# A change to a kernel

A Trainium2 kernel in raw Bass. Each change is traced through the code before it is run; then its result is given, and at the end why.

## The inputs

The reference program's inputs, by name, type and shape:

~~~text
L0_attn_hidden_states: float32 [16, 256, 128]
L0_attn_Wq: float32 [128, 128]
L0_attn_bq: float32 [128]
L0_attn_Wk: float32 [128, 128]
L0_attn_bk: float32 [128]
L0_attn_Wv: float32 [128, 128]
L0_attn_bv: float32 [128]
L0_attn_W1: float32 [128, 128]
L0_attn_b1: float32 [128]
L0_attn_W2: float32 [128, 16]
L0_attn_b2: float32 [16]
L0_ffn_router_w: float32 [32, 128]
L0_ffn_router_bias: float32 [32]
L0_ffn_gate_w: float32 [32, 128, 128]
L0_ffn_up_w: float32 [32, 128, 128]
L0_ffn_down_w: float32 [32, 128, 128]
L0_ffn_sgate_w: float32 [512, 128]
L0_ffn_sup_w: float32 [512, 128]
L0_ffn_sdown_w: float32 [128, 512]
L1_attn_ln1_g: float32 [128]
L1_attn_ln1_b: float32 [128]
L1_attn_ln2_g: float32 [128]
L1_attn_ln2_b: float32 [128]
L1_attn_time_decay: float32 [128]
L1_attn_time_first: float32 [128]
L1_attn_time_mix_k: float32 [128]
L1_attn_time_mix_v: float32 [128]
L1_attn_time_mix_r: float32 [128]
L1_attn_att_Wk: float32 [128, 128]
L1_attn_att_Wv: float32 [128, 128]
L1_attn_att_Wr: float32 [128, 128]
L1_attn_att_Wo: float32 [128, 128]
L1_attn_cm_k: float32 [128]
L1_attn_cm_r: float32 [128]
L1_attn_ffn_Wk: float32 [512, 128]
L1_attn_ffn_Wr: float32 [128, 128]
L1_attn_ffn_Wv: float32 [128, 512]
L1_ffn_shared_w1: float32 [512, 128]
L1_ffn_shared_w2: float32 [128, 512]
L1_ffn_experts_w1: float32 [8, 512, 128]
L1_ffn_experts_w2: float32 [8, 128, 512]
L1_ffn_gate_w: float32 [8, 128]
~~~

## The kernel

This version passes the check below. Parts that the changes do not touch are left out, as marked.

~~~python
import itertools
from contextlib import ExitStack
import numpy as np
import concourse.bass as bass
from concourse import mybir
F32 = mybir.dt.float32
F32R = mybir.dt.float32r
BF16 = mybir.dt.bfloat16
I32 = mybir.dt.int32
ALU = mybir.AluOpType
ACT = mybir.ActivationFunctionType
AX = mybir.AxisListType
P = 128
NB, T = 16, 256
TILES = NB * T // P
GROUPS = 8
TPG = TILES // GROUPS
# ... lines 18 to 20 left out
N = TILES * P
# ... lines 22 to 44 left out
def pipelined(eng, n, step):
    assert n % 2 == 0
    step(0, 0)
    with eng.Fori(0, n // 2 - 1) as i2:
# ... lines 49 to 54 left out
def groups(eng, group):
    group(0, True)
    with eng.Fori(1, GROUPS) as g:
# ... lines 58 to 64 left out
class Chain:
    def __init__(self, eng, sem, base=0):
        self.eng, self.sem, self.base, self.n = eng, sem, base, 0
# ... lines 68 to 70 left out
    def wait(self):
        self.eng.wait_ge(self.sem, FROM + self.base + self.n)
# ... lines 73 to 75 left out
def build(nc, a, out):
    top = ExitStack()
    with top:
# ... lines 79 to 90 left out
        def plain_semaphore(name):
# ... lines 92 to 105 left out
        h_tok = keep("h_tok", N)
# ... lines 107 to 196 left out
        with ExitStack() as s:
            x_loaded = [semaphore("x_loaded") for _ in range(XPARTS)]
            made = semaphore("constants_made")
            with nc.Block() as block:
                @block.sync
                def _(sp):
                    per = NB // XPARTS
                    for i in range(XPARTS):
                        sp.dma_start(x_tok[:, i * per * T:(i + 1) * per * T].rearrange("p (b u c) -> p b u c", u=TPB, c=P),
# ... lines 206 to 226 left out
def attention0(nc, a, env):
    x_tok, y_tok, h_tok = env["x_tok"], env["y_tok"], env["h_tok"]
    ident, ones = env["ident"], env["ones"]
    phase = ExitStack()
    with phase:
# ... lines 232 to 243 left out
        with ExitStack() as s:
            def tb(name, cols, dt=F32, rows=P):
                return s.enter_context(nc.sbuf_tensor(name, [rows, cols], dt))
            sem = lambda n: env["semaphore"](n)
# ... lines 248 to 256 left out
            rows_fm = {"q": h_tok, "k": y_tok}
# ... lines 258 to 277 left out
            with nc.Block() as block:
                @block.sync
                def _(sp):
                    for n in w:
                        sp.dma_start(w[n][:, :], a[n]).then_inc(weights, 16)
                    for n in b:
                        sp.dma_start(b[n][:, :], a[n]).then_inc(weights, 16)
                    for i, n in enumerate("qk"):
                        sp.dma_start(w_qk[:, i * P:(i + 1) * P], a["W" + n]).then_inc(weights, 16)
                        sp.dma_start(b_qk[:, i * P:(i + 1) * P],
                                     a["b" + n].rearrange("c o -> o c").partition_broadcast(P)).then_inc(weights, 16)
                    sp.wait_ge(cleared, FROM + 4)
                    for r in range(2):
                        sp.dma_start(w2[:, r * HR:r * HR + HEADS], a["W2"]).then_inc(weights, 16)
                        sp.dma_start(b2[r * HR:r * HR + HEADS, :], a["b2"]).then_inc(weights, 16)
                    for rows, done in zip(env["sorted_rows"], env["rows_cleared"]):
                        for x in rows:
                            sp.dma_start(x.rearrange("(p n) c -> p n c", p=P),
# ... lines 296 to 305 left out
                def _(pe):
                    env["transposes"](pe, h_tok, ps[6:8], rows_ready, fm_ps, fm_sb, range(GPH))
                    pe.wait_ge(weights, FROM + WLOADS * 16)
                    hf = h_fm[:, :].rearrange("p (b t l) -> p l b t", t=HI, l=LO)
                    for half in range(2):
# ... lines 311 to 322 left out
                        if not half:
                            env["transposes"](pe, h_tok, ps[6:8], rows_ready, fm_ps, fm_sb, range(GPH, GROUPS))
# ... lines 325 to 395 left out
                def _(dve):
# ... lines 397 to 414 left out
                    def normed(g):
                        for t in range(g * TPG, (g + 1) * TPG):
                            last = nc.vector.tensor_scalar(h_tok[:, t * P:(t + 1) * P], x_tok[:, t * P:(t + 1) * P],
# ... lines 418 to 490 left out
            sem = lambda n: env["semaphore"](n)
# ... lines 492 to 745 left out
                        signs = quad >= QS // 2
                        if quad == 0:
                            pe.wait_ge(masks_dve, FROM + (b_ + 1) * (QS // 2))
                            pe.wait_ge(vals_ready, FROM + b_ + 1)
                            pe.wait_ge(sums_out, FROM + b_)
                        if quad == QS // 2:
                            pe.wait_ge(masks_act, FROM + (b_ + 1) * (QS // 2))
                            for ic in range(TPB):
                                for j in range(TPB):
                                    vo = (j * HEADS + HALF) * HV
                                    nc.tensor.matmul(pso[ic * 2 + 1][:, 0:HALF * HV], ones_bf[:, :],
                                                     vals[parity][:, vo:vo + HALF * HV], start=(j == 0), stop=False,
                                                     skip_group_check=True)
                        for h in range(HQ):
                            head = quad * HQ + h
                            o = (head % HALF) * HV
                            for ic in range(TPB):
                                for j in range(TPB):
                                    vo = (j * HEADS + head) * HV
                                    last = nc.tensor.matmul(
                                        pso[ic * 2 + head // HALF][:, o:o + HV],
                                        mask[parity][quad][j][:, h * T + ic * P:h * T + ic * P + P],
                                        vals[parity][:, vo:vo + HV], start=(j == 0 and not signs),
                                        stop=(j == TPB - 1), skip_group_check=True)
                        last.then_inc(masked, 1)
                    def step(b_, parity):
                        now, before = not is_at(b_, NB), not is_at(b_, 0)
                        if now:
                            spread_q(b_, 0)
                        if before:
                            mask_values(b_ - 1, 1 - parity, 0)
                            mask_values(b_ - 1, 1 - parity, 1)
                        if now:
                            spread_q(b_, 2)
                        if before:
                            mask_values(b_ - 1, 1 - parity, 2)
                            mask_values(b_ - 1, 1 - parity, 3)
                        if now:
                            spread_q(b_, 1)
                            spread_q(b_, 3)
                    pipelined(pe, NB, step)
WE0, WE1 = 3 * P, 2 * CH1 * P
BIG = float(2 ** 30)
def routed(nc, a, env, layer):
    x_tok, y_tok, h_tok, ident = (env[n] for n in ("x_tok", "y_tok", "h_tok", "ident"))
    stats, mean, rstd, spread = (env[n] for n in ("stats", "mean", "rstd", "spread"))
    gated = layer == 0
    E, K, SH, WE = ((E0, K0, SH0, WE0), (E1, K1, CH1, WE1))[layer]
    pre = f"e{layer}_"
    LW = E + 8
    NP, PT, GPP = 2, TILES // 2, GROUPS // 2
    PE_COLS = PT * E
    JT = -(-(K * PT + E - 1) // TPG) * TPG
    JQ = JT // TPG
    QUADS = NP * JQ
# ... lines 801 to 806 stand in the diff
    assert ROWS == (ROWS0, ROWS1)[layer]
    ys = [nc.dram_tensor(f"{pre}ys{i}", (ROWS, P), F32, kind="Internal").ap() for i in range(1 if gated else NP)]
    if gated:
        assert ROWS == ROWS0
        ys.append(env["ys0"])
    OVER = NP - 1 if gated else NP
    with ExitStack() as s:
        def tb(name, cols, dt=F32, rows=P):
            return s.enter_context(nc.sbuf_tensor(pre + name, [rows, cols], dt))
        def bank(name, n=1):
            return s.enter_context(nc.psum_tensor(pre + "ps_" + name, [P, n * GW], F32))
        sem = lambda n: env["semaphore"](pre + n)
        plain = lambda n: env["plain_semaphore"](pre + n)
        SPLIT = (("sgate0", SH * P), ("sup0", SH * P)) if gated else (("sw1", SH * P),)
        w_hi = {n: tb(n + "_hi", c, F32R) for n, c in SPLIT}
        w_lo = {n: tb(n + "_lo", c, F32R) for n, c in SPLIT}
        w_down = tb("w_down", SH * P)
        w_all = tb("w_all", E * WE)
        router, bias = tb("router", E), tb("bias", E) if gated else None
        if gated:
            scale_y, shift_y, shift_x = tb("scale_y", TILES), tb("shift_y", TILES), tb("shift_x", TILES)
        else:
            scale_y, shift_y, shift_x = env["scale_y1"], env["shift_y1"], env["shift_x1"]
        ADDED, SCALED, NORMED = (0, 0, 0) if gated else (GPP, 2, 2)
        logits, left = tb("logits", PT * LW), tb("left", PT * LW)
        best, chosen, total = tb("best", PT * 8), tb("chosen", PT * 8), tb("total", PT)
        mask = tb("mask", PE_COLS, BF16)
        later, ones_bf = tb("later", P, BF16), tb("ones_bf", P, BF16)
        flow, one_row = tb("flow", PE_COLS), tb("one_row", E)
        count, padded, ends, base = (tb(n, E) for n in ("count", "padded", "ends", "base"))
        upto = tb("upto", PE_COLS)
        tile_start, below, owner = tb("tile_start", 1), tb("below", E), tb("owner", 1)
        gates, places = tb("gates", TILES * E), tb("places", TILES * E)
        place8 = tb("place8", TILES * 8)
        rows_of = env["rows_of0"] if gated else tb("rows_of", TILES * K, I32)
        tile_cols = tb("tile_cols", NP * JT, I32, rows=1)
        pick, weight = tb("pick", PE_COLS), env["weight0"] if gated else tb("weight", K * TILES)
        hidden, h_turned = ([tb(f"{n}{i}", GW) for i in range(2)] for n in ("hidden", "h_turned"))
        silu = [tb(f"silu{i}", GW) for i in range(2)] if gated else None
        x_rows = [tb(f"x_rows{i}", GW) for i in range(XB)]
        w_stage = x_rows[:len(SPLIT)]
        OWN = 4 if gated else GROUPS
        h_hi, h_lo = ([tb(f"{n}{i}", GW, F32R) for i in range(OWN)] for n in ("h_hi", "h_lo"))
        h_fm = [tb(f"h_fm{i}", GW) for i in range(OWN)]
        with ExitStack() as lent:
            def early(name, dt=F32):
                return [lent.enter_context(nc.sbuf_tensor(f"{pre}{name}{g}", [P, GW], dt)) for g in range(OWN, GROUPS)]
            h_hi, h_lo, h_fm = h_hi + early("h_hi", F32R), h_lo + early("h_lo", F32R), h_fm + early("h_fm")
        y_rows = [tb(f"y_rows{i}", GW) for i in range(YB)]
        got = [tb(f"got{i}", K * P) for i in range(GB)]
        x_turned = [tb(f"x_turned{i}", GW) for i in range(2)]
        L = logits[:, :].rearrange("p (t e) -> p t e", e=LW)
        R = left[:, :].rearrange("p (t e) -> p t e", e=LW)
        B = best[:, :].rearrange("p (t e) -> p t e", e=8)
        C = chosen[:, :].rearrange("p (t e) -> p t e", e=8)
        M = mask[:, :].rearrange("p (t e) -> p t e", e=E)
        G = gates[:, :].rearrange("p (t e) -> p t e", e=E)
        PL = places[:, :].rearrange("p (t e) -> p t e", e=E)
        P8 = place8[:, :].rearrange("p (t e) -> p t e", e=8)
        if gated:
            ps_gu = [bank(f"gu{i}", 2) for i in range(2)]
            ps_x = [bank(f"x{i}") for i in range(2)]
            ps_h, ps_y = bank("h"), bank("y")
            ps_t, ps_l, ps_count, ps_sum = ps_x[0], ps_x[1], ps_h, [ps_y]
        else:
            ps_up, ps_hh, ps_yy = ([bank(f"{n}{i}") for i in range(2)] for n in ("up", "h", "y"))
            ps_x, ps_l = [bank("x")], bank("l")
            ps_t, ps_count, ps_sum = ps_x[0], ps_hh[0], ps_yy
        small, big, staged = map(sem, ("small", "big", "staged"))
        hi_made, lo_made, constants = map(sem, ("hi_made", "lo_made", "constants"))
        y_scaled, y_normed, x_added, x_scaled = map(sem, ("y_scaled", "y_normed", "x_added", "x_scaled"))
        stats_own, root_own, hi_sb, table_read = map(sem, ("stats_own", "root_own", "hi_sb", "table_read"))
        h_ready, fm_ps, fm_sb, lo_sb, logit_ps, logit_sb = map(
            sem, ("h_ready", "fm_ps", "fm_sb", "lo_sb", "logit_ps", "logit_sb"))
        shifted, exped, mask_ready, counted, summed, ranked, placed, owner_ready, owner_ps = map(
# ... lines 882 to 888 stand in the diff
        x_ps, x_sb, first_ps, t_silu, t_hidden, h_ps, h_sb, y_ps, y_sb = map(
            sem, ("x_ps", "x_sb", "first_ps", "t_silu", "t_hidden", "h_ps", "h_sb", "y_ps", "y_sb"))
        combined, own = sem("combined"), sem("own")
        c_loaded = sem("c_loaded") if gated else None
        normed, x_ready = sem("normed"), sem("x_ready")
        x_stats_done = sem("x_stats_done") if gated else sem("out_stored")
        def tile(x, t):
# ... lines 896 to 901 stand in the diff
                sp.dma_start(router[:, :], a["router" if gated else "gate_w1"]).then_inc(small, 16)
                if gated:
                    sp.dma_start(bias[:, :], a["router_bias"].partition_broadcast(P)).then_inc(small, 16)
                for i, (n, c) in enumerate(SPLIT):
                    sp.dma_start(w_stage[i][:, :], a[n]).then_inc(staged, 16)
                sp.dma_start(w_down[:, :], a["sdown0" if gated else "sw2"]).then_inc(big, 16)
                WC = E // 4 * WE
                for i in range(4):
                    sp.dma_start(w_all[:, i * WC:(i + 1) * WC],
                                 a["w0" if gated else "w1"][:, i * WC:(i + 1) * WC]).then_inc(big, 16)
                if gated:
                    for n in RWKV_IN:
                        sp.dma_start(env["c_in"][n][:, :], a[n]).then_inc(c_loaded, 16)
                sp.wait_ge(lo_made, FROM + len(SPLIT))
                for n in range(QUADS + LAG):
# ... lines 917 to 924 stand in the diff
                                     xs[part][q * GW:(q + 1) * GW].rearrange("(t p) c -> p t c", p=P)).then_inc(
                                         loaded[n % XB], 16)
                    if n >= LAG:
                        m = n - LAG
                        sp.wait_ge(y_sb, FROM + m + 1)
                        sp.dma_start(ys[m // JQ][m % JQ * GW:(m % JQ + 1) * GW].rearrange("(t p) c -> p t c", p=P),
                                     y_rows[m % YB][:, :].rearrange("p (t c) -> p t c", c=P)).then_inc(stored[m % YB], 16)
                if not gated:
                    for g in range(GROUPS):
                        sp.wait_ge(x_ready, FROM + g + 1)
                        sp.dma_start(env["out"][g * BPG:(g + 1) * BPG].rearrange("b (u p) c -> p b u c", p=P),
                                     group(x_tok, g).rearrange("p (b u c) -> p b u c", u=TPB, c=P)).then_inc(
                                         x_stats_done, 16)
                    sp.wait_ge(x_stats_done, FROM + 16 * GROUPS)
                else:
                    for i in range(YB):
                        sp.wait_ge(stored[i], FROM + 16 * ((QUADS - 1 - i) // YB + 1))
                    sp.wait_ge(c_loaded, FROM + 16 * len(RWKV_IN))
            @block.gpsimd
            def _(pool):
                nc.gpsimd.memset(ones_bf[:, :], 1.0).then_inc(constants, 1)
                nc.gpsimd.memset(later[:, :], -1.0).then_inc(constants, 1)
                nc.gpsimd.memset(one_row[:, :], 1.0).then_inc(constants, 1)
                flow3 = flow[:, :].rearrange("p (e t) -> p e t", t=PT)
                nc.gpsimd.memset(flow3[:, :, 0:1], 0.0).then_inc(constants, 1)
                nc.gpsimd.memset(flow3[:, :, 1:PT], 1.0).then_inc(constants, 1)
                nc.gpsimd.iota(tile_start[:, 0:1], pattern=[[P * P, 1]], base=0, channel_multiplier=P,
                               allow_small_or_imprecise_dtypes=True).then_inc(constants, 1)
                pool.wait_ge(constants, FROM + 6)
                nc.gpsimd.affine_select(out=later[:, :], in_=later[:, :], compare_op=ALU.is_ge, fill=0.0, base=0,
                                        pattern=[[-1, P]], channel_multiplier=1).then_inc(constants, 1)
                for i, (n, c) in enumerate(SPLIT):
                    pool.wait_ge(staged, FROM + 16 * len(SPLIT))
                    nc.gpsimd.tensor_copy(w_hi[n][:, :], w_stage[i][:, :]).then_inc(hi_made, 1)
                    pool.wait_ge(hi_made, FROM + i + 1)
                    nc.gpsimd.tensor_tensor(w_lo[n][:, :], w_stage[i][:, :], w_hi[n][:, :].bitcast(F32),
                                            ALU.subtract).then_inc(lo_made, 1)
                if gated:
                    env["renew_semaphores"](pool)
                pool.wait_ge(cleared, 16 * NP)
                for part in range(NP):
                    pool.wait_ge(placed, FROM + part + 1)
                    for t in range(part * PT, (part + 1) * PT):
# ... lines 968 to 976 stand in the diff
                        pool.wait_ge(stored[i], FROM + 16 * ((last - 1 - i) // YB + 1))
                    for t in range(part * PT, (part + 1) * PT):
                        if t >= GB:
                            pool.wait_ge(combined, FROM + t - GB + 1)
                        for k in range(K):
                            nc.gpsimd.indirect_dma_start(
                                out=got[t % GB][:, k * P:(k + 1) * P], out_offset=None, in_=ys[part],
                                in_offset=bass.IndirectOffsetOnAxis(ap=rows_of[:, t * K + k:t * K + k + 1], axis=0),
                                bounds_check=ROWS - 1).then_inc(gathered[t % GB], 16)
            @block.tensor
            def _(pe):
                def turn(g):
                    if g >= NORMED:
                        pe.wait_ge(h_ready, FROM + g + 1 - NORMED)
                    pe.wait_ge(fm_sb, FROM + g)
                    for t in range(TPG):
                        last = nc.tensor.transpose(ps_t[:, t * P:(t + 1) * P], tile(h_tok, g * TPG + t), ident[:, :])
                    last.then_inc(fm_ps, 1)
                def route(g):
                    if g == 0:
                        pe.wait_ge(small, FROM + (32 if gated else 16))
                    pe.wait_ge(fm_sb, FROM + g + 1)
                    i = g % GPP
                    if i == 0 and g:
                        pe.wait_ge(owner_ps, FROM + g // GPP)
                        pe.wait_ge(table_read, FROM + g // GPP)
                    for t in range(TPG):
                        last = nc.tensor.matmul(ps_l[:, (i * TPG + t) * E:(i * TPG + t + 1) * E],
                                                h_fm[g][:, t * P:(t + 1) * P], router[:, :], start=True, stop=True)
                    last.then_inc(logit_ps, 1)
                def totals(part):
                    if part == 0:
                        pe.wait_ge(constants, FROM + 7)
                    pe.wait_ge(mask_ready, FROM + part + 1)
                    nc.tensor.matmul(ps_count[:, 0:PE_COLS], ones_bf[:, :], M.rearrange("p t e -> p e t"),
                                     start=True, stop=True).then_inc(counted, 1)
                def ranks(part):
                    pe.wait_ge(summed, FROM + part + 1)
                    nc.tensor.matmul(ps_count[:, 0:PE_COLS], later[:, :], mask[:, :], start=True, stop=True).then_inc(ranked, 1)
                def owners(part):
                    pe.wait_ge(owner_ready, FROM + part + 1)
                    nc.tensor.matmul(ps_l[0:1, 0:P], owner[:, :], ident[:, :], start=True, stop=True).then_inc(owner_ps, 1)
                def products(dst, name, o, g):
                    wh, wl = w_hi[name][:, o:o + P], w_lo[name][:, o:o + P]
                    nc.tensor.matmul(dst, wl, h_hi[g][:, :], start=True, stop=False)
                    nc.tensor.matmul(dst, wh, h_lo[g][:, :], start=False, stop=False)
                    return nc.tensor.matmul(dst, wh, h_hi[g][:, :], start=False, stop=True)
                def shared_first(n):
                    g, i = divmod(n, SH)
                    if n == 0:
                        pe.wait_ge(lo_made, FROM + len(SPLIT))
                    if i == 0:
                        pe.wait_ge(lo_sb, FROM + g + 1)
                    pe.wait_ge(hidden_ready, FROM + max(n - 1, 0))
# ... lines 1031 to 1095 left out
                def gate_up(n):
                    pe.reg_load(cols[n % 3], tile_cols[0:1, n * TPG:(n + 1) * TPG])
                    pe.wait_ge(x_sb, FROM + n + 1)
                    pe.wait_ge(t_hidden, FROM + max(n - 1, 0))
                    for t in range(TPG):
                        col = pe.snap(cols[n % 3][t], min_val=0, max_val=top)
                        last = nc.tensor.matmul(ps_gu[n % 2][:, t * 2 * P:(t + 1) * 2 * P],
                                                x_turned[n % 2][:, t * P:(t + 1) * P], at(w_all, col, 2 * P),
                                                start=True, stop=True)
                    last.then_inc(first_ps, 1)
                def turn_h(n):
                    pe.wait_ge(t_hidden, FROM + n + 1)
                    pe.wait_ge(h_sb, FROM + n)
                    for t in range(TPG):
                        o = slice(t * P, (t + 1) * P)
                        last = nc.tensor.transpose(ps_h[:, o], hidden[n % 2][:, o], ident[:, :])
                    last.then_inc(h_ps, 1)
                def down(n):
                    pe.wait_ge(h_sb, FROM + n + 1)
                    pe.wait_ge(y_sb, FROM + n)
                    for t in range(TPG):
                        o = slice(t * P, (t + 1) * P)
                        col = pe.snap(cols[n % 3][t], min_val=0, max_val=top)
                        last = nc.tensor.matmul(ps_y[:, o], h_turned[n % 2][:, o], at(w_all, col + 2 * P, P),
                                                start=True, stop=True)
                    last.then_inc(y_ps, 1)
                def up_wide(n):
                    q, t = divmod(n, TPG)
                    if t == 0:
                        pe.reg_load(cols[q % 2], tile_cols[0:1, n:n + TPG])
                        pe.wait_ge(x_sb, FROM + q + 1)
                    pe.wait_ge(t_hidden, FROM + max(n - 1, 0))
                    col = pe.snap(cols[q % 2][t], min_val=0, max_val=top)
                    nc.tensor.matmul(ps_up[n % 2][:, :], x_turned[q % 2][:, t * P:(t + 1) * P], at(w_all, col, CH1 * P),
                                     start=True, stop=True).then_inc(first_ps, 1)
                def turn_wide(n):
                    pe.wait_ge(t_hidden, FROM + n + 1)
                    pe.wait_ge(h_sb, FROM + max(n - 1, 0))
                    for i in range(CH1):
                        o = slice(i * P, (i + 1) * P)
                        last = nc.tensor.transpose(ps_hh[n % 2][:, o], hidden[n % 2][:, o], ident[:, :])
                    last.then_inc(h_ps, 1)
                def down_wide(n):
                    q, t = divmod(n, TPG)
                    pe.wait_ge(h_sb, FROM + n + 1)
                    if t == 0:
                        pe.wait_ge(y_sb, FROM + max(q - 1, 0))
                    for i in range(CH1):
                        col = pe.snap(cols[q % 2][t], min_val=0, max_val=top)
                        last = nc.tensor.matmul(ps_yy[q % 2][:, t * P:(t + 1) * P], h_turned[n % 2][:, i * P:(i + 1) * P],
                                                at(w_all, col + (CH1 + i) * P, P), start=(i == 0), stop=(i == CH1 - 1),
                                                skip_group_check=True)
                    last.then_inc(y_ps, 1)
                turn_x(0)
                if gated:
# ... lines 1151 to 1160 stand in the diff
                    for n in range(QUADS * TPG + 2):
                        if n < QUADS * TPG:
                            up_wide(n)
                        if 1 <= n <= QUADS * TPG:
                            turn_wide(n - 1)
                        if n % TPG == 1 and n // TPG + 1 < QUADS:
                            turn_x(n // TPG + 1)
                        if n >= 2:
                            down_wide(n - 2)
            def combine_slot(n):
                part, i = divmod(n, JQ if gated else JT)
                i -= 5 if gated else 10
                return (part - 1) * PT + i if part and 0 <= i < PT else None
            @block.scalar
            def _(act):
                def norm_y(g):
                    act.wait_ge(y_scaled, FROM + 1)
                    for t in range(g * TPG, (g + 1) * TPG):
                        last = nc.scalar.activation(tile(y_tok, t), tile(y_tok, t), ACT.Identity,
                                                    bias=shift_y[:, t:t + 1], scale=scale_y[:, t:t + 1])
                    last.then_inc(y_normed, 1)
                def norm_x(g):
                    if g // 2 >= SCALED:
                        act.wait_ge(x_scaled, FROM + g // 2 + 1 - SCALED)
                    for t in range(g * TPG, (g + 1) * TPG):
                        last = nc.scalar.activation(tile(h_tok, t), tile(x_tok, t), ACT.Identity,
                                                    bias=shift_x[:, t:t + 1], scale=rstd[:, t:t + 1])
                    last.then_inc(h_ready, 1)
                def turned(g):
                    act.wait_ge(fm_ps, FROM + g + 1)
                    nc.scalar.activation(h_fm[g][:, :], ps_t[:, :], ACT.Copy).then_inc(fm_sb, 1)
                def high(g):
                    act.wait_ge(fm_sb, FROM + g + 1)
                    nc.scalar.activation(h_hi[g][:, :], h_fm[g][:, :], ACT.Copy).then_inc(hi_sb, 1)
                def exps(part):
                    act.wait_ge(shifted, FROM + part + 1)
                    dst = G[:, part * PT:(part + 1) * PT]
                    nc.scalar.activation(dst, dst, ACT.Exp).then_inc(exped, 1)
                def shared(n):
                    if gated:
                        act.wait_ge(gate_ps, FROM + n + 1)
                        act.wait_ge(hidden_ready, FROM + max(n - 1, 0))
                        nc.scalar.activation(silu[n % 2][:, :], ps_gu[n % 2][:, 0:GW], ACT.Silu).then_inc(silu_ready, 1)
                    else:
                        act.wait_ge(up_ps, FROM + n + 1)
                        act.wait_ge(sum_ps, FROM + max(n - 1, 0))
                        nc.scalar.activation(hidden[n % 2][:, :], ps_up[n % 2][:, :], ACT.Silu).then_inc(hidden_ready, 1)
                if gated:
                    for g in range(GPP + 2):
                        norm_y(g)
                    norm_x(0)
                else:
                    norm_x(2)
                for g in range(GPP):
                    if g + 1 < GPP and g + 1 > NORMED:
# ... lines 1216 to 1221 left out
                    turned(GPP + 1)
                    for g in range(GPP + 2):
                        high(g)
                    exps(0)
                    for g in range(GPP + 2, GROUPS):
                        norm_y(g)
                    for g in range(GPP + 2, GROUPS):
                        norm_x(g)
                        turned(g)
                        high(g)
                    for n in range(SU):
                        shared(n)
                        if n == 4:
                            exps(1)
                else:
                    for g in range(GPP):
                        high(g)
                    norm_y(GPP)
                    norm_y(GPP + 1)
                    exps(0)
                    for n in range(SU):
                        shared(n)
                        if n < 2:
                            norm_y(GPP + 2 + n)
                        if n + 2 in TURN_AT:
                            norm_x(GPP + TURN_AT.index(n + 2))
                        if n in TURN_AT:
                            turned(GPP + TURN_AT.index(n))
                            high(GPP + TURN_AT.index(n))
                        if n == 21:
                            exps(1)
                act.wait_ge(hidden_ready, FROM + SU)
                act.wait_ge(sum_ps, FROM + SU)
                def x_out(q):
                    act.wait_ge(x_ps, FROM + q + 1)
                    act.wait_ge(first_ps, FROM + max(q - 1, 0) * (1 if gated else TPG))
                    nc.scalar.activation(x_turned[q % 2][:, :], ps_x[q % len(ps_x)][:, :], ACT.Copy).then_inc(x_sb, 1)
                def silu_out(n):
                    act.wait_ge(first_ps, FROM + n + 1)
                    if gated:
                        act.wait_ge(t_hidden, FROM + max(n - 1, 0))
                        nc.scalar.activation(silu[n % 2][:, :].rearrange("p (t c) -> p t c", c=P),
                                             ps_gu[n % 2][:, :].rearrange("p (t c) -> p t c", c=2 * P)[:, :, 0:P],
                                             ACT.Silu).then_inc(t_silu, 1)
                    else:
                        act.wait_ge(h_ps, FROM + max(n - 1, 0))
                        nc.scalar.activation(hidden[n % 2][:, :], ps_up[n % 2][:, :], ACT.Silu).then_inc(t_hidden, 1)
                def h_out(n):
                    act.wait_ge(h_ps, FROM + n + 1)
                    act.wait_ge(y_ps, FROM + max(n - 1, 0))
                    nc.scalar.activation(h_turned[n % 2][:, :], (ps_h if gated else ps_hh[n % 2])[:, :],
                                         ACT.Copy).then_inc(h_sb, 1)
                x_out(0)
                steps = QUADS if gated else QUADS * TPG
# ... lines 1276 to 1285 stand in the diff
            def _(dve):
                c = Chain(dve, dve_own)
                cs, cr = Chain(dve, stats_own), Chain(dve, root_own)
                def add_x(g):
                    dve.wait_ge(y_normed, FROM + g + 1 - ADDED)
                    nc.vector.tensor_tensor(group(x_tok, g), group(x_tok, g), group(y_tok, g), ALU.add).then_inc(x_added, 1)
                    yield
                    dve.wait_ge(x_added, FROM + g + 1 - ADDED)
                    for t in range(g * TPG, (g + 1) * TPG):
                        cs.mark(nc.vector.bn_stats(stats[:, t * 6:t * 6 + 6], tile(x_tok, t)))
                        yield
                def x_scales(pair):
                    t0, t1 = 2 * pair * TPG, 2 * (pair + 1) * TPG
                    own_var, own_tmp = rstd[:, t0:t1], spread[:, t0:t1]
                    cs.wait()
                    yield from env["merge_steps"](cr, stats[:, t0 * 6:t1 * 6], mean[:, t0:t1], own_var, own_tmp, P // 2)
                    cr.mark(nc.vector.tensor_scalar(own_tmp, own_var, 1.0 / P, LN_EPS, ALU.mult, ALU.add))
                    yield
                    cr.wait()
                    yield from env["inverse_root_steps"](cr, rstd[:, t0:t1], own_tmp, env["root_tmp"][:, t0:t1])
                    nc.vector.scalar_tensor_tensor(shift_x[:, t0:t1], mean[:, t0:t1], -1.0, rstd[:, t0:t1], ALU.mult,
                                                   ALU.mult).then_inc(x_scaled, 1)
                def adds(*which):
                    for g in which:
                        yield from add_x(g)
                def split(g):
                    dve.wait_ge(hi_sb, FROM + g + 1)
                    nc.vector.tensor_tensor(h_lo[g][:, :], h_fm[g][:, :], h_hi[g][:, :].bitcast(F32),
                                            ALU.subtract).then_inc(lo_sb, 1)
                def logits_in(part):
                    dve.wait_ge(logit_ps, FROM + (part + 1) * GPP)
                    src = ps_l[:, 0:PE_COLS].rearrange("p (t e) -> p t e", e=E)
                    if gated:
                        ins = nc.vector.tensor_tensor(L[:, :, 0:E], src, bias[:, :].unsqueeze(1).broadcast_to([P, PT, E]),
                                                      ALU.add)
                    else:
                        ins = nc.vector.tensor_copy(L[:, :, 0:E], src)
                    ins.then_inc(logit_sb, 1)
                    dve.wait_ge(logit_sb, FROM + part + 1)
                def choose(part):
                    t0, t1 = part * PT, (part + 1) * PT
                    g = G[:, t0:t1]
                    logits_in(part)
                    yield
                    for t in range(PT):
                        c.mark(nc.vector.max(B[:, t], L[:, t, 0:E]))
                        if t % 8 == 7:
                            yield
                    c.wait()
                    first = B[:, :, 0:1].broadcast_to([P, PT, E])
                    nc.vector.tensor_tensor(g, L[:, :, 0:E], first, ALU.subtract).then_inc(shifted, 1)
                    c.link(nc.vector.tensor_copy(C[:, :, 0:K], B[:, :, 0:K]))
                    for t in range(PT):
                        c.mark(nc.vector.match_replace(R[:, t], C[:, t], L[:, t], -OUTSIDE))
                        if t % 4 == 3:
# ... lines 1341 to 1344 left out
                def shares(part):
                    g = G[:, part * PT:(part + 1) * PT]
# ... lines 1347 to 1351 left out
                    c.link(nc.vector.tensor_tensor(g, g, total[:, :].unsqueeze(2).broadcast_to([P, PT, E]), ALU.mult))
                def bases(part):
                    dve.wait_ge(counted, FROM + part + 1)
                    here = ps_count[:, 0:PE_COLS]
                    tot = here.rearrange("p (e t) -> p e t", t=PT)
# ... lines 1357 to 1364 left out
                def place(part):
                    t0, t1 = part * PT, (part + 1) * PT
# ... lines 1367 to 1369 left out
                    c.link(nc.vector.tensor_tensor(PL[:, t0:t1], upto[:, :].rearrange("p (e t) -> p t e", t=PT), rank, ALU.add))
# ... lines 1371 to 1374 left out
                    c.link(nc.vector.tensor_scalar(rows_of[:, t0 * K:t1 * K].rearrange("p (t k) -> p t k", k=K),
                                                   P8[:, t0:t1, 0:K], -1.0, None, ALU.add))
# ... lines 1377 to 1384 left out
                def weigh(part):
                    t0, t1 = part * PT, (part + 1) * PT
                    g = G[:, t0:t1]
                    pick3 = pick[:, :].rearrange("p (t e) -> p t e", e=E)
                    for k in range(K):
                        c.link(nc.vector.tensor_tensor(pick3, PL[:, t0:t1], P8[:, t0:t1, k:k + 1].broadcast_to([P, PT, E]),
# ... lines 1391 to 1478 left out
                def combine(t):
                    dve.wait_ge(gathered[t % GB], 16 * K * (t // GB + 1))
                    y = tile(y_tok, t)
                    for k in range(K):
# ... lines 1483 to 1485 left out
                        if k < K - 1:
# ... lines 1487 to 1534 left out
                steps = QUADS + 2 if gated else QUADS * TPG + 2
                for n in range(steps):
                    if gated:
                        if n < QUADS:
# ... lines 1539 to 1551 left out
                for t in range((NP - 1) * PT, OVER * PT):
# ... lines 1553 to 1555 left out
                if gated:
                    dve.wait_ge(x_stats_done, FROM + PT)
def rwkv(nc, a, env):
    x_tok, y_tok, h_tok, ident = env["x_tok"], env["y_tok"], env["h_tok"], env["ident"]
# ... lines 1560 to 1564 left out
    with ExitStack() as s:
# ... lines 1566 to 1573 left out
        sem = lambda n: env["semaphore"]("c_" + n)
# ... lines 1575 to 1598 left out
        GPP, PT, GB = GROUPS // 2, TILES // 2, 2 * TPG
# ... lines 1600 to 1625 left out
        def tile(x, g, t):
            return x[:, (g * TPG + t) * P:(g * TPG + t + 1) * P]
        def col(x, g, t):
            return x[:, g * TPG + t:g * TPG + t + 1]
        with nc.Block() as block:
            @block.sync
            def _(sp):
                for n in ("ffn_Wk", "ffn_Wv"):
                    sp.dma_start(mats[n][:, :], a[n]).then_inc(loaded, 16)
                sp.wait_ge(loaded, FROM + 32)
            @block.vector
            def _(dve):
# ... lines 1638 to 1737 left out
                def attended(g):
                    dve.wait_ge(o_ps, FROM + g + 1)
                    dve.wait_ge(h_rows, FROM + g + 1)
                    nc.vector.tensor_tensor(group(h_tok, g), ps_o[:, :], group(h_tok, g), ALU.add).then_inc(o_sb, 1)
                    dve.wait_ge(o_sb, FROM + g + 1)
                    dve.wait_ge(rows2, FROM + g)
                    env["group_stats"](cn, group(h_tok, g), g_stats)
# ... lines 1745 to 1755 left out
                def rows_out(g):
                    dve.wait_ge(prod_ready, FROM + g + 1)
                    nc.vector.scalar_tensor_tensor(group(y_tok, g), prod[:, :], 0.5, group(h_tok, g), ALU.mult,
# ... lines 1759 to 1766 left out
                def gathered_in(j):
                    g = GPP + j
                    for t in range(g * TPG, (g + 1) * TPG):
                        dve.wait_ge(gathered[t % GB], 16 * K0 * ((t - PT) // GB + 1))
# ... lines 1771 to 1806 left out
                def front_y():
                    dve.wait_ge(stats_done, FROM + PT)
                    yield from front_root(stats[:, 0:PT * 6], mean[:, 0:PT], scale_y1[:, 0:PT], spread[:, 0:PT],
                                          shift_y1[:, 0:PT], front_scaled, slice(0, PT))
                def front_x(half):
                    t0, t1 = half * PT // 2, (half + 1) * PT // 2
# ... lines 1813 to 1825 left out
                def second_stream(n):
                    if 0 <= n - 1 < GPP:
                        yield from tail_added(n - 1)
                    if n in (2, 4):
                        yield from row_scales(PT + (n - 2) * TPG, PT + n * TPG)
# ... lines 1831 to 1855 left out
            def _(act):
                nc.scalar.activation(decay[:, :], vec["time_decay"][:, :], ACT.Exp).then_inc(derived, 1)
                def rows_in(g):
# ... lines 1859 to 1863 left out
                    for t in range(TPG):
                        last = nc.scalar.activation(tile(h_tok, g, t), tile(x_tok, g, t), ACT.Identity,
# ... lines 1866 to 1908 left out
                def rows_mid(g):
                    act.wait_ge(scaled2, FROM + g + 1)
                    for t in range(TPG):
                        last = nc.scalar.activation(tile(y_tok, g, t), tile(h_tok, g, t), ACT.Identity,
# ... lines 1913 to 1925 left out
                def front_norm_x(g):
                    act.wait_ge(front_ready, FROM + g // 2 + 1)
                    for t in range(TPG):
                        last = nc.scalar.activation(tile(h_tok, g, t), tile(x_tok, g, t), ACT.Identity,
# ... lines 1930 to 1967 left out
            def _(pool):
                for t in range(PT, TILES):
                    if t - PT >= GB:
                        pool.wait_ge(combined, FROM + ((t - PT - GB) // TPG + 1) * TPG)
                    for k in range(K0):
                        nc.gpsimd.indirect_dma_start(
                            out=got[t % GB][:, k * P:(k + 1) * P], out_offset=None, in_=env["ys0"],
                            in_offset=bass.IndirectOffsetOnAxis(ap=rows_of0[:, t * K0 + k:t * K0 + k + 1], axis=0),
                            bounds_check=ROWS0 - 1).then_inc(gathered[t % GB], 16)
# ... lines 1977 to 2081 left out
~~~

## The check

Each version is built for the chip and then run in the instruction-level simulator with its race detector on. The run must end, and the outputs must be finite and agree with the reference within bounds. A version can fail by a data race, a semaphore race, a deadlock, NaN or inf, wrong values, a read of memory that it has not written, or a refusal by the build. The simulator fills memory that was never written with NaN and refuses most reads of bytes that still belong to an earlier tile.

## Change 1, to the kernel above

~~~diff
--- before.py
+++ after.py
@@ -801,6 +801,7 @@
     ROWS = JT * P
     SU = GROUPS * SH
     XB, YB, GB, LAG = 4, 4, 4 if gated else 8, 6 if gated else 5
+    PACE = 8 // K
     TURN_AT = (9, 12, 15, 18)
     AT_TOTALS, AT_RANKS, AT_OWNERS = (17, 19, 22) if gated else (23, 26, 29)
     xs, cleared = env["sorted_rows"][layer], env["rows_cleared"][layer]
@@ -882,7 +883,7 @@
             sem, ("shifted", "exped", "mask_ready", "counted", "summed", "ranked", "placed", "owner_ready", "owner_ps"))
         dve_own, gate_ps, up_ps, silu_ready, hidden_ready, sum_ps, sum_out = map(
             sem, ("dve_own", "gate_ps", "up_ps", "silu_ready", "hidden_ready", "sum_ps", "sum_out"))
-        scattered = [plain(f"scattered{i}") for i in range(GROUPS)]
+        scattered = [plain(f"scattered{i}") for i in range(3)]
         loaded = [sem(f"loaded{i}") for i in range(XB)]
         stored = [sem(f"stored{i}") for i in range(YB)]
         gathered = [plain(f"gathered{i}") for i in range(GB)]
@@ -896,6 +897,8 @@
             return x[:, t * P:(t + 1) * P]
         def group(x, g):
             return x[:, g * GW:(g + 1) * GW]
+        def landed(eng, chunk):
+            eng.wait_ge(scattered[chunk % 3], 16 * PACE * K * (chunk // 3 + 1))
         with nc.Block() as block:
             @block.sync
             def _(sp):
@@ -917,8 +920,8 @@
                     if n < QUADS:
                         part, q = divmod(n, JQ)
                         if q == 0:
-                            for g in range(part * GPP, (part + 1) * GPP):
-                                sp.wait_ge(scattered[g], 16 * TPG * K)
+                            for i in range((part + 1) * PT // PACE - 3, (part + 1) * PT // PACE):
+                                landed(sp, i)
                         if n >= XB:
                             sp.wait_ge(x_ps, FROM + n - XB + 1)
                         sp.dma_start(x_rows[n % XB][:, :].rearrange("p (t c) -> p t c", c=P),
@@ -968,9 +971,9 @@
                         for k in range(K):
                             nc.gpsimd.indirect_dma_start(
                                 out=xs[part], out_offset=bass.IndirectOffsetOnAxis(ap=rows_of[:, t * K + k:t * K + k + 1], axis=0),
-                                in_=tile(h_tok, t), in_offset=None, bounds_check=ROWS - 1).then_inc(scattered[t // TPG], 16)
-                        if (t + 1) * K % 8 == 0:
-                            pool.wait_ge(scattered[t // TPG], 16 * K * (t % TPG + 1))
+                                in_=tile(h_tok, t), in_offset=None, bounds_check=ROWS - 1).then_inc(scattered[t // PACE % 3], 16)
+                        if (t + 1) % PACE == 0 and t >= PACE:
+                            landed(pool, t // PACE - 1)
                 for part in range(OVER):
                     last = (part + 1) * JQ
                     for i in range(YB):
@@ -1151,10 +1154,10 @@
                     for n in range(QUADS + 2):
                         if n < QUADS:
                             gate_up(n)
+                        if 1 <= n <= QUADS:
+                            turn_h(n - 1)
                         if n + 1 < QUADS:
                             turn_x(n + 1)
-                        if 1 <= n <= QUADS:
-                            turn_h(n - 1)
                         if n >= 2:
                             down(n - 2)
                 else:
@@ -1276,10 +1279,10 @@
                 for n in range(steps + 1):
                     if n < steps:
                         silu_out(n)
+                    if n:
+                        h_out(n - 1)
                     if gated and n + 1 < QUADS:
                         x_out(n + 1)
-                    if n:
-                        h_out(n - 1)
                     if not gated and n % TPG == 1 and n // TPG + 1 < QUADS:
                         x_out(n // TPG + 1)
             @block.vector
~~~

### Trace

1. The hunks in order.
 - `PACE = 8 // K` is a new Python constant.
 - `scattered` shrinks from `GROUPS` = 8 plain semaphores to 3.
 - `landed(eng, chunk)` waits on `scattered[chunk % 3]` for `16 * PACE * K * (chunk // 3 + 1)`.
 - SP's wait before the first load of a part moves from four group totals to the last three chunks of that part.
 - Pool's scatters increment `scattered[t // PACE % 3]`, and Pool waits for the previous chunk, not the current one.
 - PE, gated: `turn_h(n - 1)` moves before `turn_x(n + 1)` (`ps_h`, `ps_x`, `h_ps`, `x_ps`).
 - ACT, gated: `h_out(n - 1)` moves before `x_out(n + 1)` (`h_turned`, `x_turned`, `h_sb`, `x_sb`).

2. Chunk arithmetic. `TILES` = 16*256/128 = 32, `TPG` = 4, `PT` = 16. `K0` and `K1` are in lines left out. For K from 1 to 8, `8 // K` is one of 8, 4, 2, 1, and each divides 16, so no chunk crosses a part and `PT // PACE` is exact. Each chunk has `PACE * K` DMAs of 16 increments, which is exactly the factor in `landed`. For K = 4: PACE = 2, 8 chunks a part, 128 increments a chunk. Chunk 0 uses semaphore 0 to 128, chunk 3 takes it to 256, and chunk 15 takes it to 768, with `15 // 3 + 1` = 6 and 6*128 = 768. The counts agree.

3. Can a later chunk's early completions satisfy a wait meant for an earlier one? The Trainium skill's DMA page warns of this when two DMAs in flight share a semaphore. Pool issues chunk 0 with no wait, chunk 1 and then `landed(0)`, chunk 2 and then `landed(1)`, chunk 3 and then `landed(2)`. Chunk 3 shares semaphore 0 with chunk 0 and is issued only after `landed(0)` passed at its full 128. In general chunk c+3 follows `landed(c)` and `landed(c+1)`, so at most two chunks are in flight, on different semaphores. Within a chunk several DMAs share one semaphore, but every wait asks for the sum of all of them. Each threshold can therefore be met by only one set of increments.

4. Does SP see every scatter of its part? With K = 4, part 0: `range(5, 8)` gives chunk 5 on semaphore 2 for 256, chunk 6 on semaphore 0 for 384, and chunk 7 on semaphore 1 for 384. Semaphore 2 carries chunks 2, 5; semaphore 0 carries 0, 3, 6; semaphore 1 carries 1, 4, 7. All eight are covered. Part 1: chunks 13, 14, 15 on semaphores 1, 2, 0 for 640, 640, 768, covering all sixteen.
 Pool may already be issuing chunk 8 on semaphore 2 while SP waits for 256. Chunk 8 follows `landed(pool, 5)`, issued after chunk 6, so 256 was reached before any increment of chunk 8 began. The same holds for chunk 9 against 6 and chunk 10 against 7. A late SP wait merely reads a larger value whose first 256 or 384 are the wanted ones.

5. Small K. With K = 1, PACE = 8 and part 0 has chunks 0 and 1; `range(-1, 2)` includes chunk -1. Python gives `-1 % 3` = 2 and `-1 // 3 + 1` = 0, so that wait is for at least 0 and holds at once. Chunks 0 and 1 then cover the part. Part 1 waits for chunks 1, 2, 3; chunk 3 asks 256 on semaphore 0, which also covers chunk 0. With K = 2 a part has four chunks and `range(1, 4)` covers 0 through semaphore 0 at 256.

6. What did Pool's dropped final wait protect? Formerly Pool left the scatter loop with everything landed. Now chunk 15 (K = 4) may be in flight, reading `tile(h_tok, t)` and `rows_of` and writing `xs[1]`. The reader of `xs[1]` is SP, which waits for the chunk. Pool's next work is gathers from `ys[part]` into `got`, touching neither `h_tok` nor `xs`, and only reading `rows_of`. Later phases rewrite `h_tok`, but SP's own stream in this Block has the completion wait. At the part boundary, the last chunk of part 0 can be in flight while `place(1)` runs; that writes `rows_of[:, t0 * K:t1 * K]` with t0 = 16, disjoint from the columns of part 0. The printed `norm_x` writes in this phase fill `h_tok` before `placed` of their part. No unprotected reuse appears.

7. Two chunks in flight means up to 16 outstanding indirect scatters where 8 were the limit. The Trainium skill names descriptor overflow on the Pool queue as a hang cause. Each scatter moves 128 rows of 512 bytes. Pool's gathers, of the same row count, are held only by the `combined` wait, GB*K at once: 16 for K = 4, and 8*4 = 32 in `rwkv`. So the scatters gain no depth beyond what this queue carries elsewhere. Rows written by different scatters were already unordered inside one chunk, so distinct destinations are required in either version.

8. The gated PE and ACT order, first trips.
 n = 0: PE does `gate_up(0)` and `turn_x(1)`; ACT does `silu_out(0)` and `x_out(1)`; no change.
 n = 1: PE does `gate_up(1)` (needs `x_sb` 2, from ACT trip 0), `turn_h(0)` (needs `t_hidden` 1, from `silu_out(0)` through DVE), then `turn_x(2)`. ACT does `silu_out(1)` (first_ps 2), `h_out(0)` (h_ps 1), `x_out(2)` (x_ps 3, first_ps 1). Each producer stands ahead of its consumer.
 n = 10: `turn_h(9)` needs t_hidden 10 and h_sb 9; `h_out(8)` gave h_sb 9 in ACT trip 9. `h_out(9)` needs h_ps 10 from this PE trip and y_ps 8 from `down(7)` in PE trip 9. `down(8)` needs h_sb 9. No cycle.
 n = QUADS: `turn_h(QUADS-1)` meets `h_out(QUADS-1)` and no x step runs.

9. Can SP and DVE close a loop now that `turn_x` stands behind `turn_h`? SP trip s loads after x_ps s-3, that is `turn_x(s-4)` in PE trip s-5, now behind t_hidden s-5. The earliest `combine`, at slot JQ+5, needs part 0's last store at SP trip JQ+5. That needs x_ps JQ+2, so PE trip JQ, so t_hidden JQ, which DVE passed well before slot JQ+5. The y_sb JQ it also needs belongs to quad JQ-1. Reuse of `y_rows[m % 4]` needs store m-4 at SP trip m+2, hence PE trip m-3 and t_hidden m-3, again behind DVE's position. It stays acyclic; the body of the DVE loop is left out, but nothing in the diff touches it.

10. Hazards in banks and buffers after the swap. `turn_x(n+1)` overwrites `ps_x[(n+1) % 2]`, last read by `x_out(n-1)`; `gate_up(n)` on the same queue has waited for x_sb n+1. `turn_h` waits h_sb n-1 before reusing the single `ps_h`. `x_out(n+1)` waits first_ps n, so `gate_up(n-1)` has finished with that `x_turned`. `h_out(n-1)` waits y_ps n-2, so `down(n-3)` has finished with that `h_turned`. `cols[n % 3]` keeps its positions. Ungated ACT order is unchanged, since its `x_out` already stood after `h_out`.

11. Weighing. No fault is found. The riskiest new access is SP's load of `xs[part]` while Pool recycles three semaphores; `landed(pool, t // PACE - 1)` before each reuse, with SP's three cumulative waits, closes it. Left-out lines could hold another use of `scattered`, which leaves small doubt. The forecast is a pass.

Verdict before the run: it passes the check (chance of passing: 88 in 100).

### Result

The version passed the check. It also gave the right result on a Trainium2 chip.

## Why change 1 passed

A near version failed with a semaphore race:

~~~text
SemaphoreRace: Pool (I-2868) waits for semaphore $220 e0_scattered0_118 >= 128, which can be met by Pool (I-2820) (incremented it to 16), Pool (I-2823) (incremented it to 32), Pool (I-2826) (incremented it to 48), Pool (I-2829) (incremented it to 64), Pool (I-2832) (incremented it to 80), Pool (I-2835) (incremented it to 96), Pool (I-2838) (incremented it to 112), Pool (I-2841) (incremented it to 128) and also by Pool (I-2844) (incremented it to 144), Pool (I-2847) (incremented it to 160), Pool (I-2850) (incremented it to 176), Pool (I-2853) (incremented it to 192), Pool (I-2856) (incremented it to 208), Pool (I-2859) (incremented it to 224), Pool (I-2862) (incremented it to 240), Pool (I-28 [cut]
~~~

From that version to this one:

~~~diff
--- before.py
+++ after.py
@@ -802,4 +802,5 @@
     SU = GROUPS * SH
     XB, YB, GB, LAG = 4, 4, 4 if gated else 8, 6 if gated else 5
+    PACE = 8 // K
     TURN_AT = (9, 12, 15, 18)
     AT_TOTALS, AT_RANKS, AT_OWNERS = (17, 19, 22) if gated else (23, 26, 29)
@@ -883,5 +884,5 @@
         dve_own, gate_ps, up_ps, silu_ready, hidden_ready, sum_ps, sum_out = map(
             sem, ("dve_own", "gate_ps", "up_ps", "silu_ready", "hidden_ready", "sum_ps", "sum_out"))
-        scattered = [plain(f"scattered{i}") for i in range(GROUPS)]
+        scattered = [plain(f"scattered{i}") for i in range(3)]
         loaded = [sem(f"loaded{i}") for i in range(XB)]
         stored = [sem(f"stored{i}") for i in range(YB)]
@@ -897,4 +898,6 @@
         def group(x, g):
             return x[:, g * GW:(g + 1) * GW]
+        def landed(eng, chunk):
+            eng.wait_ge(scattered[chunk % 3], 16 * PACE * K * (chunk // 3 + 1))
         with nc.Block() as block:
             @block.sync
@@ -918,6 +921,6 @@
                         part, q = divmod(n, JQ)
                         if q == 0:
-                            for g in range(part * GPP, (part + 1) * GPP):
-                                sp.wait_ge(scattered[g], 16 * TPG * K)
+                            for i in range((part + 1) * PT // PACE - 3, (part + 1) * PT // PACE):
+                                landed(sp, i)
                         if n >= XB:
                             sp.wait_ge(x_ps, FROM + n - XB + 1)
@@ -969,8 +972,7 @@
                             nc.gpsimd.indirect_dma_start(
                                 out=xs[part], out_offset=bass.IndirectOffsetOnAxis(ap=rows_of[:, t * K + k:t * K + k + 1], axis=0),
-                                in_=tile(h_tok, t), in_offset=None, bounds_check=ROWS - 1).then_inc(scattered[t // TPG], 16)
-                        u = t - 8 // K
-                        if (t + 1) * K % 8 == 0 and u >= part * PT:
-                            pool.wait_ge(scattered[u // TPG], 16 * K * (u % TPG + 1))
+                                in_=tile(h_tok, t), in_offset=None, bounds_check=ROWS - 1).then_inc(scattered[t // PACE % 3], 16)
+                        if (t + 1) % PACE == 0 and t >= PACE:
+                            landed(pool, t // PACE - 1)
                 for part in range(OVER):
                     last = (part + 1) * JQ
~~~

The weak place is Pool's relaxed pacing: it issues the next chunk before waiting for the previous one. The near version did this with one semaphore per four-tile group. There the scatters still incremented `scattered[t // TPG]`, so a chunk and its successor in one group shared the `scattered[u // TPG]` on which Pool waited.

The message shows it. Pool (I-2868) waits for `e0_scattered0_118` >= 128. The eight DMAs I-2820 to I-2841 can meet that, and so can I-2844 and later ones, which were already issued. The DMA page gives the reason: DMAs in flight finish on up to 16 engines independently, so a later DMA's increments can fill an earlier one's count.

Here `scattered[t // PACE % 3]` puts neighbouring chunks on different semaphores. `landed(pool, t // PACE - 1)` lets chunk c+3 start only after chunk c reached its full sum. Three semaphores keep the previous chunk, the current one and the next apart.

SP's three `landed(sp, i)` waits name the last chunk on each semaphore. The thresholds are cumulative, so they cover the whole part. Chunk 8 cannot reach semaphore 2 before chunk 5's 256 is complete.

The PE and ACT swaps keep every producer ahead of its consumer: `h_out(n - 1)` needs only `turn_h(n - 1)` and `down(n - 3)`.

The trace in hindsight. Step 3 decided it, and steps 4 and 5 checked the thresholds SP relies on; recounted, their values hold.

Step 7 is false where it says the gathers are "held only by the `combined` wait". Each part's gathers in `routed` also stand behind `pool.wait_ge(stored[i], ...)`. Its depths of 16 and 32 for K = 4 are not changed by that.

The trace worked with K = 4, a value not printed. The message fits four or eight scatters per tile in layer 0, and the chunk is eight DMAs either way. Step 9 rested partly on the left-out DVE loop body and step 11 on a possible unseen use of `scattered`. The simulator pass closes both doubts for the check, and the chip gave the right result in its run.

To carry over. When a pacing wait is moved to lag one chunk behind the DMAs being issued, check that the chunk waited for and every later chunk issued before a wait has shown it landed use different semaphores, and that each reuse follows a full-count wait. Where the semaphores are recycled, recount the cumulative threshold of every other waiter.
